# A change to a kernel

A Trainium2 kernel in raw Bass. Each change is traced through the code before it is run; then its result is given, and at the end why.

## The inputs

From the reference program:

~~~python
kernel_name = 'mk_decoder_preln_d1_seqx_r8_d90bc3'
~~~

The reference program's inputs, by name, type and shape:

~~~text
x: float32 [64, 64, 128]
ctx_1024: float32 [64, 64, 128]
L0_attn_W_DQ: float32 [128, 32]
L0_attn_b_DQ: float32 [32]
L0_attn_W_UQ: float32 [32, 1024]
L0_attn_b_UQ: float32 [1024]
L0_attn_W_DKV: float32 [128, 32]
L0_attn_b_DKV: float32 [32]
L0_attn_W_UK: float32 [32, 1024]
L0_attn_b_UK: float32 [1024]
L0_attn_W_UV: float32 [32, 1024]
L0_attn_b_UV: float32 [1024]
L0_attn_W_QR: float32 [32, 256]
L0_attn_b_QR: float32 [256]
L0_attn_W_KR: float32 [128, 32]
L0_attn_b_KR: float32 [32]
L0_attn_W_O: float32 [1024, 128]
L0_attn_b_O: float32 [128]
L0_xattn_Wg: float32 [128, 8]
L0_xattn_bg: float32 [8]
L0_xattn_W1: float32 [8, 128, 512]
L0_xattn_b1: float32 [8, 512]
L0_xattn_W2: float32 [8, 512, 128]
L0_xattn_b2: float32 [8, 128]
L0_ffn_gate_w: float32 [32, 128]
L0_ffn_gate_bias: float32 [32]
L0_ffn_w_gate: float32 [32, 64, 128]
L0_ffn_w_up: float32 [32, 64, 128]
L0_ffn_w_down: float32 [32, 128, 64]
L0_ffn_sh_gate: float32 [128, 128]
L0_ffn_sh_up: float32 [128, 128]
L0_ffn_sh_down: float32 [128, 128]
~~~

## The kernel

This version passes the check below. Parts that the changes do not touch are left out, as marked.

~~~python
import math
from contextlib import ExitStack
import concourse.bass as bass
from concourse import mybir
F32 = mybir.dt.float32
F32R = mybir.dt.float32r
U32 = mybir.dt.uint32
I32 = mybir.dt.int32
ALU = mybir.AluOpType
ACT = mybir.ActivationFunctionType
AX = mybir.AxisListType
ds = bass.ds
P = 128
T, D = 4096, 128
NT = T // P
ST = 512
NS = T // ST
TPS = ST // P
S = 64
SPT = P // S
H, DK, DC, DR = 8, 128, 32, 32
QR = DC + 1
KV = DC + DR
HP = H // 2
KR = S + QR
E1, F1 = 8, 512
FB = F1 // P
NC1 = E1 * FB
NBK = (2 * T + E1 * (ST - 1)) // ST
NCB = NBK * FB
E2, I2 = 32, 64
NP2 = E2 // 2
NC2 = NP2 + 1
# ... lines 34 to 40 stand in the diff
            cq=((-5, 0),), kvS=((-4, 0),), cqS=((-3, 0),), kvlo=((-3, 0),),
            keys=((-3, 0), (-3, 1), (-2, 2), (-2, 3)), kst=((-2, 0), (-2, 1), (-1, 2), (-1, 3)), v=((0, 0),), vh=((1, 0),))
LAG = dict(exp=1, sum=2, norm=3, pT=4, u=5, out=6, rstd=7, xs=9, scatter=10)
LEAD = 12
TAIL = 11
def head_steps(n, names):
    return [(name, (n - offset) // TPS, part) for name in names for offset, part in HEAD[name]
            if (n - offset) % TPS == 0 and 0 <= (n - offset) // TPS < NS]
SM_SCALE = 1.0 / math.sqrt(DK + DR)
HUGE = 1e30
LAG1, NB1, RB1, WB, XB, BB = 4, 6, 4, 3, 3, 6
LAG2, RB2, CB2, TB2 = 3, 4, 3, 5
SC = 4
BG = 2
# ... lines 55 to 61 left out
    def __init__(self, eng, sem, per=0):
        self.eng, self.sem, self.per, self.base, self.k = eng, sem, per, 0, 0
    def round(self, j):
        self.base, self.k = j * self.per, 0
    def done(self, ins):
        self.k += 1
        ins.then_inc(self.sem, 1)
        self.eng.wait_ge(self.sem, self.base + self.k)
    def end(self):
        assert self.k == self.per, (self.k, self.per)
def decoder_kernel(nc, x, ctx_in, W_DQ, b_DQ, W_UQ, b_UQ, W_DKV, b_DKV, W_UK, b_UK, W_UV, b_UV, W_QR, b_QR,
# ... lines 73 to 76 left out
    def row(ap):
        return ap.rearrange("(o n) -> o n", o=1)
    def col(ap):
        return ap.rearrange("(n o) -> n o", o=1)
    x_v, out_v, ctx_v = tiles(x), tiles(out), tiles(ctx_in)
    xs = nc.dram_tensor("x_sorted", (NBK * ST, D), F32, kind="Internal").ap()
# ... lines 83 to 85 left out
    with ExitStack() as stack:
        def allocator(st):
            return lambda name, shape, dt=F32: st.enter_context(nc.sbuf_tensor(name, shape, dt))
        sb = allocator(stack)
        bank = [stack.enter_context(nc.psum_tensor(f"bank{i}", [P, 512], F32)) for i in range(4)]
        score_banks = stack.enter_context(nc.psum_tensor("score_banks", [P, 2, 512], F32))
# ... lines 92 to 100 stand in the diff
        ident = sb("ident", [P, P])
        before = sb("before", [P, GR, GR])
        mhalf = sb("mhalf", [P, NT])
        meps = sb("meps", [P, TPS])
        spare = sb("spare", [P, 1])
        one = sb("one", [P, 1])
        warm = sb("warm", [P, 1])
        mv1 = sb("mv1", [P, NT, 2])
        nm1 = sb("nm1", [P, NT])
        wts = sb("wts", [P, NT, 2])
        posi = sb("posi", [P, NT, 2], U32)
# ... lines 112 to 118 stand in the diff
            kb = sb("kb", [P, HP])
            Nov = sb("Nov", [P, 2, D])
            obz = sb("obz", [P, D])
            wdqh, wdql = (sb(n, [P, KR], F32R) for n in ("wdqh", "wdql"))
            wkvh, wkvl = (sb(n, [P, 2 * KV], F32R) for n in ("wkvh", "wkvl"))
            bq = sb("bq", [KR, 1])
            bkv = sb("bkv", [2 * KV, 1])
            vf = sb("vf", [P, 2, TPS * SPT, 2, DC])
            lgt, pick, pick2, pa, pb = (sb(n, [P, NT, E1]) for n in ("lgt", "pick", "pick2", "pa", "pb"))
# ... lines 128 to 134 left out
            nblk, nexc, ninc, nbase = (sb(n, [P, E1]) for n in ("nblk", "nexc", "ninc", "nbase"))
# ... lines 136 to 182 stand in the diff
            h1h, h1l = (a(n, [P, NB1, ST], F32R) for n in ("h1h", "h1l"))
            yT = a("yT", [P, 2, ST])
# ... lines 185 to 195 stand in the diff
            accS = a("accS", [P, ST])
# ... lines 197 to 209 left out
        def gate_bank1(n):
# ... lines 211 to 220 stand in the diff
        s_xg = [sem(f"sorted_in{i}") for i in range(XB)]
        s_y = [sem(f"sorted_out{i}") for i in range(2)]
        s_sc = [sem(f"scattered{i}") for i in range(SC)]
        s_yg = [[sem(f"gathered{i}_{h}") for h in range(2)] for i in range(2)]
        s_pchain, s_dchain = sem("pool_chain"), sem("dve_chain")
        s_stat, s_rstd1 = sem("ln1_stats"), sem("ln1_rstd")
        s_ctp, s_cxT, s_lg1, s_lgt = (
            sem(n) for n in ("ctx_transposed", "ctxT", "router1_logits", "router1_logits_read"))
        s_shift, s_exp1 = sem("router1_shifted"), sem("router1_exp")
        s_picked, s_rank, s_pos, s_eb = (
# ... lines 231 to 237 stand in the diff
            "u_ps uh o_ps x1 bst mva eps rstd xs").split()}
        B = {n: sem("f1_" + n) for n in (
            "xT_ps xh xl up r hh hl dn yT yt_ps ysb w1h w1l w2h w2l").split()}
        F = {n: sem("f2_" + n) for n in (
            "up gate act rc t dn accS tp x2 cmb1 cmb bst pstat prstd pnb pxn pxT_ps fxh xT fxl lg sc cw c_ps cT "
            "chain").split()}
# ... lines 244 to 250 stand in the diff
                c = g % 4 * 4
                return [(hi[:, c:c + 4, :], lo[:, c:c + 4, :] if lo is not None else None, slice(0, 4))]
# ... lines 253 to 301 stand in the diff
                if b >= WB:
                    sp.wait_ge(B["w1l"], b - WB + 1)
                    sp.wait_ge(B["w2l"], b - WB + 1)
                if b >= BB:
                    sp.wait_ge(B["yT"], b - BB + 1)
# ... lines 307 to 325 left out
            for b in range(NBK):
                if b + XB < NBK:
                    load_sorted(b + XB)
                if b + WB < NBK:
# ... lines 330 to 335 stand in the diff
                sp.wait_ge(F["x2"], i + 1)
                sp.dma_start(out_v[:, i * TPS:(i + 1) * TPS, :], x_all[:, i * TPS:(i + 1) * TPS, :]).then_inc(s_out, 16)
            def spread_c(j):
                sp.wait_ge(F["cT"], j + 1)
                sp.dma_start(cs[j], cT[:, :]).then_inc(s_cs, 16)
                sp.wait_ge(s_cs, 16 * (j + 1))
                rows = cs[j].rearrange("(k q) t -> q k t", q=2)
                for g in range(NBG):
                    at = slice(g * BG, (g + 1) * BG)
# ... lines 345 to 359 left out
            sp.wait_ge(s_out, 16 * NS)
        @block.gpsimd
        def _(pool):
            ch = Chain(pool, s_pchain)
# ... lines 364 to 380 stand in the diff
            pool.affine_select(out=before[:, :, :], in_=before[:, :, :], compare_op=ALU.is_gt, fill=0.0,
                               base=0, pattern=[[1, GR], [-1, GR]], channel_multiplier=0).then_inc(s_consts, 1)
            pool.iota(thr[:, :], pattern=[[ST, E1]], base=0, channel_multiplier=0,
                      allow_small_or_imprecise_dtypes=True).then_inc(s_consts, 1)
            pool.iota(blk[:, :], pattern=[[1, NBK]], base=0, channel_multiplier=0,
                      allow_small_or_imprecise_dtypes=True).then_inc(s_consts, 1)
            pool.memset(onesM[:, :], 1.0).then_inc(s_consts, 1)
            ch.done(pool.memset(tri[:, :], 1.0))
# ... lines 389 to 402 stand in the diff
                pool.tensor_tensor(at, at, rden[:, n % NP, :, :].to_broadcast([P, H, S]), ALU.mult)\
                    .then_inc(A["p"], 1)
            def rstd_pair(m):
                pool.wait_ge(A["mva"], m + 1)
                at = mva[:, (m - 1) % 8:(m - 1) % 8 + 2, 1]
# ... lines 408 to 484 left out
        def _(act):
# ... lines 486 to 535 stand in the diff
                    ins.then_inc(A["xn"], 1)
            def head(name, m, part):
                q = m % 2
                if name == "xn":
                    normalise1(m, part)
                if name == "xh":
                    act.wait_ge(A["xT"], m + 1)
                    if m >= 1:
                        act.wait_ge(A["cq_ps"], m)
                    copy(xnh[:, :], bank[1][:, :]).then_inc(A["xh"], 1)
                if name == "kvS":
                    act.wait_ge(A["kv_ps"], m + 1)
                    act.activation(kvS[:, q, :], bank[2][:, :], ACT.Identity, bias=bkv[:, :])
                    act.activation(ckvD[:, q, :, :, :], bank[2][0:DC, :].rearrange("p (b s) -> p b s", s=S).unsqueeze(2)
                                   .to_broadcast([DC, TPS * SPT, 2, S]), ACT.Identity, bias=bkv[0:DC, :])\
                        .then_inc(A["kvh"], 1)
                if name == "cqS":
                    act.wait_ge(A["cq_ps"], m + 1)
                    if m >= 2:
                        act.wait_ge(A["s_ps"], (m - 1) * TPS)
                    act.activation(cq[:, q, :], bank[3][0:KR, :], ACT.Identity, bias=bq[:, :]).then_inc(A["cq"], 1)
                if name == "kst":
                    act.wait_ge(A["k_ps"], m * HP + part + 1)
                    if m >= 2 and part == 0:
                        act.wait_ge(A["s_ps"], (m - 1) * TPS)
                    act.activation(kst[:, q, part, :], bank[2 + part % 2][0:KR, :], ACT.Identity,
                                   bias=kb[0:KR, part:part + 1]).then_inc(A["kst"], 1)
                if name == "vh":
                    act.wait_ge(A["v_ps"], m + 1)
                    if m >= 2:
                        act.wait_ge(A["u_ps"], (m - 1) * TPS)
                    vp = bank[1][:, 0:TPS * SPT * DC].rearrange("p (b c) -> p b c", c=DC)
                    for j in range(2):
                        at = slice(j * S, (j + 1) * S)
                        ins = copy(vf[at, q, :, j, :], vp[at, :, :])
                    ins.then_inc(A["vh"], 1)
            act.wait_ge(s_rstd1, 1)
            def exponent(n):
                act.wait_ge(A["sm"], n + 1)
                at = sm[:, n % NP, :]
                act.activation(at, at, ACT.Exp, scale=SM_SCALE).then_inc(A["exp"], 1)
            def transposed_p(n):
                act.wait_ge(A["pT_ps"], n + 1)
                if n >= 1:
                    act.wait_ge(A["u_ps"], n)
                copy(ph[:, :], bank[6][:, :]).then_inc(A["ph"], 1)
            def values(n):
                act.wait_ge(A["u_ps"], n + 1)
                if n >= 1:
                    act.wait_ge(A["o_ps"], n)
# ... lines 586 to 600 stand in the diff
                act.wait_ge(B["xT_ps"], b + 1)
                if b >= 2:
                    act.wait_ge(B["up"], FB * (b - 1))
                copy(xh[:, b % 2, :], bank[6][:, :]).then_inc(B["xh"], 1)
# ... lines 605 to 649 left out
            def prep_c(j):
# ... lines 651 to 653 left out
                copy(cT[:, :], bank[7][0:E2, :]).then_inc(F["cT"], 1)
            def acc_out(j):
                act.wait_ge(F["dn"], (j + 1) * NC2)
# ... lines 657 to 662 stand in the diff
            prep_sc(0)
# ... lines 664 to 684 left out
        def _(dve):
            tt, ts = dve.tensor_tensor, dve.tensor_scalar
# ... lines 687 to 728 stand in the diff
                ch.done(dve.tensor_reduce(top[:, :, :], values, AX.X, ALU.max))
# ... lines 730 to 788 left out
            def head(name, m, part):
                q = m % 2
                if name == "xl":
                    dve.wait_ge(A["xh"], m + 1)
                    tt(xnl[:, :], bank[1][:, :], xnh[:, :].bitcast(F32), ALU.subtract).then_inc(A["xl"], 1)
                if name == "kvlo":
                    dve.wait_ge(A["kvh"], m + 1)
                    at = kvS[KV:2 * KV, q, :]
                    dve.scalar_tensor_tensor(at, bank[2][KV:2 * KV, :], bkv[KV:2 * KV, :], at.bitcast(F32),
                                             ALU.add, ALU.subtract).then_inc(A["kv"], 1)
# ... lines 799 to 857 left out
            for n in range(NCB):
# ... lines 859 to 862 left out
                    sorted_low(b + 1)
# ... lines 864 to 869 stand in the diff
                for c in range(2):
# ... lines 871 to 951 left out
            for i in range(NS):
                for p in range(NC2):
# ... lines 954 to 966 left out
                    else:
# ... lines 968 to 973 left out
                        tt(t_s[:, n % TB2, :], rc_s[:, m % CB2, :], bcb[:, p - 1, :], ALU.mult).then_inc(F["t"], 1)
            residual(NS - 1)
        @block.tensor
        def _(pe):
            mm = pe.matmul
# ... lines 979 to 1011 stand in the diff
                mm(dst, wqr_a[:, h, :, :].rearrange("p r c -> p (r c)"), ident[0:QR, 0:S], start=False, stop=True)
            for h in range(H):
# ... lines 1014 to 1047 stand in the diff
                return mm(dst, wl, xh, start=False, stop=stop)
            def blocks(ap, b):
                return ap.rearrange("p (c b s) -> p c b s", b=SPT, s=S)[:, :, b, :]
            def head(name, m, part):
                q = m % 2
                if name == "xT":
                    pe.wait_ge(A["xn"], m + 1)
                    if m >= 2:
                        pe.wait_ge(A["vh"], m - 1)
                    for t in range(TPS):
                        ins = transpose(bank[1][:, t * P:(t + 1) * P], xn[:, q, t, :])
# ... lines 1059 to 1064 stand in the diff
                if name == "cq":
                    if m >= 1:
                        pe.wait_ge(A["kst"], m * HP)
                    three(bank[3][0:KR, :], wdqh[:, :], wdql[:, :], xnh[:, :], xnl[:, :]).then_inc(A["cq_ps"], 1)
# ... lines 1069 to 1074 stand in the diff
                        pe.wait_ge(A["kst"], m * HP + part - 1)
                    dst = bank[2 + part % 2][0:KR, :]
# ... lines 1077 to 1085 left out
                                        ckvD[:, q, b, :, :].rearrange("p j s -> p (j s)"))
                    ins.then_inc(A["v_ps"], 1)
# ... lines 1088 to 1095 stand in the diff
                    ins = mm(bank[0][:, 0:D], uS[:, c, :], Nov[:, c, :], start=False, stop=(c == 1))
                ins.then_inc(A["o_ps"], 1)
            def transposed_p(n):
                pe.wait_ge(A["p"], n + 1)
                if n >= 1:
                    pe.wait_ge(A["ph"], n)
                for c in range(H // 2):
                    ins = transpose(bank[6][:, c * P:(c + 1) * P], sm[:, n % NP, c * P:(c + 1) * P])
                ins.then_inc(A["pT_ps"], 1)
# ... lines 1105 to 1118 left out
            def score(n):
# ... lines 1120 to 1125 left out
                for b in range(SPT):
                    at = slice(t * P + b * S, t * P + (b + 1) * S)
                    for j in range(2):
                        rows = slice(j * S, j * S + QR)
                        ins = mm(score_banks[b * S:(b + 1) * S, j, 0:HP * S].rearrange("p (k t) -> p k t", k=HP),
                                 cq[rows, m % 2, at], kst[rows, m % 2, :, at], start=True, stop=True)
# ... lines 1132 to 1137 stand in the diff
                    mm(bank[0][:, NT * E1:2 * NT * E1], onesM[:, :], chosen, start=True, stop=True).then_inc(s_rank, 1)
# ... lines 1139 to 1184 left out
            for n in range(NCB + LAG1 + 3):
# ... lines 1186 to 1190 left out
                if 0 <= n - LAG1 < NCB:
# ... lines 1192 to 1197 stand in the diff
                n, w = i * NC2 + p, weights_of(p)
                at = slice((i % 2) * ST, (i % 2 + 1) * ST)
# ... lines 1200 to 1236 left out
            def prep_c(j):
# ... lines 1238 to 1241 left out
                    ins = transpose(bank[7][0:E2, t * P:(t + 1) * P], cw[:, t, :])
# ... lines 1243 to 1248 stand in the diff
                for p in range(NC2):
# ... lines 1250 to 1285 left out
~~~

## The check

Each version is built for the chip and then run in the instruction-level simulator with its race detector on. The run must end, and the outputs must be finite and agree with the reference within bounds. A version can fail by a data race, a semaphore race, a deadlock, NaN or inf, wrong values, a read of memory that it has not written, or a refusal by the build. The simulator fills memory that was never written with NaN and refuses most reads of bytes that still belong to an earlier tile. The race detector takes semaphore waits and drains, with what follows from them, as order. Queue order serves between TensorE's matmuls and transposes, except in the row-tile case below; on another engine it does not order a compute instruction's write after an earlier compute instruction's read, whatever the distance. It also counts as data races, when nothing orders them, two engines on one PSUM bank and 32-partition quadrant, reads included; two matmuls from different row tiles of one tiling mode into one bank and quadrant; and two Pool instructions in which different Q7 cores both read or both write the same 16 partitions, the cores being counted from each operand's start partition. A wait on an engine's compute instruction covers its earlier compute instructions. Most reads of SBUF or PSUM bytes last written under another tensor's name are refused, padding included.

## Change 1, to the kernel above

~~~diff
--- before.py
+++ after.py
@@ -34,7 +34,7 @@
 GR, GE, TOPG = 8, 4, 4
 NG = NC2 // 4 * 3 + 1
 NP = 6
-RAWS = 5
+FB2 = (0, 1, 4, 5)
 SCALE2 = 2.5
 EPS = 1e-5
 HEAD = dict(xn=((-12, 0), (-11, 1), (-9, 2), (-9, 3)), xT=((-7, 0),), xh=((-6, 0),), xl=((-5, 0),), kv=((-5, 0),),
@@ -92,9 +92,6 @@
         bank += [score_banks[:, i, :] for i in range(2)]
         bank += [stack.enter_context(nc.psum_tensor(f"bank{i}", [P, 512], F32)) for i in range(6, 8)]
         x_all = sb("x_all", [P, NT, D])
-        Gh, Gl = (sb(n, [P, NC2, P], F32R) for n in ("Gh", "Gl"))
-        Uh, Ul = (sb(n, [P, NC2, P], F32R) for n in ("Uh", "Ul"))
-        Dn = sb("Dn", [P, NC2, P])
         bT = sb("bT", [P, E1, FB + 1])
         gwT = sb("gwT", [P, E2])
         gbias = sb("gbias", [P, E2])
@@ -112,7 +109,6 @@
         ebi = sb("ebi", [P, NBK], I32)
         wraw = sb("wraw", [P, WB, 2, F1])
         bcur = sb("bcur", [P, BB, FB + 1])
-        W1h, W1l, W2h, W2l = (sb(n, [P, 2, F1], F32R) for n in ("W1h", "W1l", "W2h", "W2l"))
         with ExitStack() as outer:
             sb = allocator(outer)
             GA, GB = (sb(n, [P, HP, 2, S], F32R) for n in ("GA", "GB"))
@@ -136,47 +132,44 @@
             ebf = sb("ebf", [P, NBK])
             tri = sb("tri", [P, P])
             onesM = sb("onesM", [P, P])
-            with ExitStack() as st:
-                a = allocator(st)
-                raw = a("raw", [P, RAWS, 4, P])
-                rsh = a("rsh", [P, 3, P])
-                wq_a, wk_a, wv_a = (a(n, [QR, H, DK]) for n in ("wq_a", "wk_a", "wv_a"))
-                wqr_a = a("wqr_a", [QR, H, 2, KV])
-                wo_a = a("wo_a", [P, H, D])
-                hq = a("hq", [P, H, S])
-                hkD = a("hkD", [P, H, 2, KV])
-                hkb = a("hkb", [P, H, 1])
-                hv = a("hv", [P, H, QR])
-                wdq_f, wkv_f = a("wdq_f", [P, KR]), a("wkv_f", [P, 2 * KV])
-                b1f = a("b1f", [NC1, P])
-                gwf = a("gwf", [E2, D])
-                bo_row = a("bo_row", [1, D])
-                brow, gbrow = a("brow", [1, E1]), a("gbrow", [1, E2])
-                bgb = a("bgb", [P, E1])
-                ones_r = a("ones_r", [1, P])
-                wg_a = a("wg_a", [P, E1])
-                b2r = a("b2r", [E1, D])
-                cst = wraw[:, 0:2, 0, :].rearrange("p b (t d) -> p b t d", t=TPS)
-                cxT = (hq[:, :, :].rearrange("p h c -> p (h c)"),
-                       hkD[:, 0:4, :, :].rearrange("p h r c -> p (h r c)"))
-                st6 = pick[:, :, 0:6]
-            with ExitStack() as st:
-                a = allocator(st)
-                xn = a("xn", [P, 2, TPS, D])
-                xnh, xnl = (a(n, [P, ST], F32R) for n in ("xnh", "xnl"))
-                cq = a("cq", [KR, 2, ST])
-                kvS = a("kvS", [2 * KV, 2, ST], F32R)
-                ckvD = a("ckvD", [DC, 2, TPS * SPT, 2, S])
-                kst = a("kst", [KR, 2, HP, ST])
-                smax, ssum, rden = (a(n, [P, NP, H, 1]) for n in ("smax", "ssum", "rden"))
-                sm = a("sm", [P, NP, H * S])
-                ph = a("ph", [P, H * S])
-                uS = a("uS", [P, 2, P])
-                st6a = a("st6a", [P, 2, 6])
-                mva = a("mva", [P, 8, 2])
-                xsb = a("xsb", [P, SC, D])
+            a = sb
+            ctxb = a("ctxb", [P, NS, TPS, P])
+            cxT = a("cxT", [P, 2, ST])
+            wq_a, wk_a, wv_a = (a(n, [QR, H, DK]) for n in ("wq_a", "wk_a", "wv_a"))
+            wqr_a = a("wqr_a", [QR, H, 2, KV])
+            wo_a = a("wo_a", [P, H, D])
+            hq = a("hq", [P, H, S])
+            hkD = a("hkD", [P, H, 2, KV])
+            hkb = a("hkb", [P, H, 1])
+            hv = a("hv", [P, H, QR])
+            wdq_f, wkv_f = a("wdq_f", [P, KR]), a("wkv_f", [P, 2 * KV])
+            b1f = a("b1f", [NC1, P])
+            gwf = a("gwf", [E2, D])
+            bo_row = a("bo_row", [1, D])
+            brow, gbrow = a("brow", [1, E1]), a("gbrow", [1, E2])
+            bgb = a("bgb", [P, E1])
+            ones_r = a("ones_r", [1, P])
+            wg_a = a("wg_a", [P, E1])
+            b2r = a("b2r", [E1, D])
+            st6 = pick[:, :, 0:6]
+            xn = a("xn", [P, 2, TPS, D])
+            xnh, xnl = (a(n, [P, ST], F32R) for n in ("xnh", "xnl"))
+            cq = a("cq", [KR, 2, ST])
+            kvS = a("kvS", [2 * KV, 2, ST], F32R)
+            ckvD = a("ckvD", [DC, 2, TPS * SPT, 2, S])
+            kst = a("kst", [KR, 2, HP, ST])
+            smax, ssum, rden = (a(n, [P, NP, H, 1]) for n in ("smax", "ssum", "rden"))
+            sm = a("sm", [P, NP, H * S])
+            ph = a("ph", [P, H * S])
+            uS = a("uS", [P, 2, P])
+            st6a = a("st6a", [P, 2, 6])
+            mva = a("mva", [P, 8, 2])
+            xsb = a("xsb", [P, SC, D])
+        late = stack.enter_context(ExitStack())
+        bcb = allocator(late)("bcb", [P, NP2, ST])
         with ExitStack() as st:
             a = allocator(st)
+            W1h, W1l, W2h, W2l = (a(n, [P, 2, F1], F32R) for n in ("W1h", "W1l", "W2h", "W2l"))
             xg = a("xg", [P, XB, TPS, D])
             xh, xl = (a(n, [P, 2, ST], F32R) for n in ("xh", "xl"))
             r1 = a("r1", [P, RB1, ST])
@@ -185,11 +178,13 @@
             ysb = a("ysb", [P, 2, TPS, D])
         with ExitStack() as st:
             a = allocator(st)
+            Gh, Gl = (a(n, [P, NC2, P], F32R) for n in ("Gh", "Gl"))
+            Uh, Ul = (a(n, [P, NC2, P], F32R) for n in ("Uh", "Ul"))
+            Dn = a("Dn", [P, NC2, P])
             yg = a("yg", [P, 2, TPS, 2, D])
             fxh, fxl = (a(n, [P, 2 * ST], F32R) for n in ("fxh", "fxl"))
             cT = a("cT", [E2, ST])
             cw = a("cw", [P, TPS, E2])
-            bcb = a("bcb", [P, NP2, ST])
             r_s = a("r_s", [P, RB2, ST])
             rc_s = a("rc_s", [P, CB2, ST])
             t_s = a("t_s", [P, TB2, ST])
@@ -211,10 +206,11 @@
             return bank[(0, 1, 4, 5)[n % 4]]
         def sem(name):
             return stack.enter_context(nc.semaphore(name))
-        s_small, s_xin, s_rsh = (sem(n) for n in ("small_in", "x_in", "raw_shared_in"))
-        s_raw = [sem(f"raw_in{i}") for i in range(RAWS)]
-        s_ctx = [sem(f"ctx_in{i}") for i in range(2)]
-        s_consts = sem("consts")
+        s_small, s_heads, s_proj, s_split = (sem(n) for n in ("small_in", "heads_in", "proj_in", "split_in"))
+        s_xin = [sem(f"x_in{i}") for i in range(2)]
+        s_late = sem("f2_weights_in")
+        s_ctx = [sem(f"ctx_in{i}") for i in range(NS)]
+        s_ident, s_consts = sem("ident"), sem("consts")
         s_zsrc, s_zero = sem("zeros_made"), sem("scratch_zeroed")
         s_w = [sem(f"expert_in{i}") for i in range(WB)]
         s_b = [sem(f"expert_bias_in{i}") for i in range(BB)]
@@ -231,7 +227,7 @@
             sem(n) for n in ("router1_picked", "router1_ranks", "router1_positions", "block_experts"))
         s_rows, s_rowsS = sem("rows_spread"), sem("rows_read")
         s_hps, s_hT, s_gps, s_G = (sem(n) for n in ("heads_transposed", "hT", "absorbed", "absorbed_read"))
-        s_gsplit, s_orow = sem("attn_weights_split"), sem("orow")
+        s_gsplit, s_gb, s_orow = sem("attn_weights_split"), sem("keys_low"), sem("orow")
         s_f2ps, s_f2h, s_f2l = sem("f2_transposed"), sem("f2_high"), sem("f2_low")
         A = {n: sem("at_" + n) for n in (
             "xn xb xT xh xl kv_ps kvh kv cq_ps cq k_ps kst v_ps vh s_ps max sm exp sum rden p pT_ps ph "
@@ -244,7 +240,8 @@
         s_cs = sem("c_rows_out")
         s_bc = [sem(f"c_broadcast{g}") for g in range(4)]
         s_out = sem("out_done")
-        N_SMALL = 16 * (4 + 3 + 2 + 2 + 2 + 4 + 4 + 7)
+        N_SMALL = 16 * (2 + 4 + 7)
+        NX, N_CONSTS = 8, 9
         def f2_dst(g):
             if g < NG - 1:
                 hi, lo = ((Gh, Gl), (Uh, Ul), (Dn, None))[g // 4]
@@ -253,49 +250,50 @@
             return [(hi[:, NP2:NC2, :], lo[:, NP2:NC2, :] if lo is not None else None, slice(n, n + 1))
                     for n, (hi, lo) in enumerate(((Gh, Gl), (Uh, Ul), (Dn, None)))]
         def f2_bank(g):
-            return bank[6 + g % 2][:, :].rearrange("p (a b) -> p a b", a=4)
+            return bank[FB2[g % 4]][:, :].rearrange("p (a b) -> p a b", a=4)
+        def f2_raw(g):
+            return bcb[:, g, :].rearrange("p (a b) -> p a b", a=4)
         def apart(dve):
             dve.memset(spare[:, :], 0.0)
         block = stack.enter_context(nc.Block())
         @block.sync
         def _(sp):
+            def load_x(part):
+                t = (slice(0, NX), slice(NX, NT))[part]
+                sp.dma_start(x_all[:, t, :], x_v[:, t, :]).then_inc(s_xin[part], 16)
             def load_ctx(i):
-                sp.dma_start(cst[:, i % 2, :, :], ctx_v[:, i * TPS:(i + 1) * TPS, :]).then_inc(s_ctx[i % 2], 16)
-            def load_raw(g):
-                w, e = (w_gate, w_up, w_down)[g // 4], slice(g % 4 * 8, g % 4 * 8 + 8)
-                if g < 8:
-                    dst, src = raw[:, g % RAWS, :, :], w[e].rearrange("e i h -> (e i) h").rearrange(
-                        "(j p) h -> p j h", p=P)
-                else:
-                    dst = raw[:, g % RAWS, :, :].rearrange("p b h -> p (b h)").rearrange("p (e i) -> p e i", e=8)
-                    src = w[e].rearrange("e h i -> h e i")
-                sp.dma_start(dst, src).then_inc(s_raw[g % RAWS], 16)
-            for g in range(RAWS):
-                load_raw(g)
-            for g in range(RAWS, NG - 1):
-                sp.wait_ge(s_f2ps, g - RAWS + 1)
-                load_raw(g)
-                if g == 6:
-                    for k in range(2):
-                        t = slice(k * NT // 2, (k + 1) * NT // 2)
-                        sp.dma_start(x_all[:, t, :], x_v[:, t, :]).then_inc(s_xin, 16)
-                if g == 8:
-                    for dst, w in ((wq_a, W_UQ), (wk_a, W_UK), (wv_a, W_UV)):
-                        sp.dma_start(dst[0:DC, :, :], w.rearrange("c (h k) -> c h k", h=H)).then_inc(s_small, 16)
-                    sp.dma_start(wo_a[:, :, :], W_O.rearrange("(h k) d -> k h d", h=H)).then_inc(s_small, 16)
-                if g == 10:
-                    for n, sh in enumerate((sh_gate, sh_up, sh_down)):
-                        sp.dma_start(rsh[:, n, :], sh).then_inc(s_rsh, 16)
-                    load_ctx(0)
-                    load_ctx(1)
+                sp.dma_start(ctxb[:, i, :, :], ctx_v[:, i * TPS:(i + 1) * TPS, :]).then_inc(s_ctx[i], 16)
+            for dst, w in ((wq_a, W_UQ), (wk_a, W_UK), (wv_a, W_UV)):
+                sp.dma_start(dst[0:DC, :, :], w.rearrange("c (h k) -> c h k", h=H)).then_inc(s_heads, 16)
+            load_x(0)
+            load_ctx(0)
+            for r in range(2):
+                sp.dma_start(wqr_a[0:DC, :, r, DC:KV], W_QR.rearrange("c (h r) -> c h r", h=H)).then_inc(s_proj, 16)
+            load_ctx(1)
+            for r in range(2):
+                sp.dma_start(wqr_a[DC:QR, :, r, DC:KV], b_QR.rearrange("(o h r) -> o h r", o=1, h=H))\
+                    .then_inc(s_proj, 16)
+            sp.dma_start(wo_a[:, :, :], W_O.rearrange("(h k) d -> k h d", h=H)).then_inc(s_proj, 16)
+            for i in range(2, 4):
+                load_ctx(i)
+            load_x(1)
+            for i in range(4, NS):
+                load_ctx(i)
             sp.wait_ge(s_zsrc, 1)
             sp.dma_start(xs_v.rearrange("b p t d -> p b (t d)"),
                          wraw[:, WB - 1, 0, :].unsqueeze(1).to_broadcast([P, NBK, F1])).then_inc(s_zero, 16)
-            for i in range(2, NS):
-                sp.wait_ge(s_ctp, i - 1)
-                load_ctx(i)
-            sp.wait_ge(s_ctp, NS)
             sp.wait_ge(s_eb, 1)
+            def load_raw(g):
+                if g == NG - 1:
+                    for n, sh in enumerate((sh_gate, sh_up, sh_down)):
+                        sp.dma_start(f2_raw(g)[:, n, :], sh).then_inc(s_late, 16)
+                    return
+                w, e = (w_gate, w_up, w_down)[g // 4], slice(g % 4 * 8, g % 4 * 8 + 8)
+                if g < 8:
+                    dst, src = f2_raw(g), w[e].rearrange("e i h -> (e i) h").rearrange("(j p) h -> p j h", p=P)
+                else:
+                    dst, src = bcb[:, g, :].rearrange("p (e i) -> p e i", e=8), w[e].rearrange("e h i -> h e i")
+                sp.dma_start(dst, src).then_inc(s_late, 16)
             def load_expert(b):
                 if b == WB - 1:
                     sp.wait_ge(s_zero, 16)
@@ -330,6 +328,8 @@
                     load_expert(b + WB)
                 if b >= 2:
                     store_sorted(b - 2)
+                if 4 <= b < 4 + NG:
+                    load_raw(b - 4)
             for b in range(NBK - 2, NBK):
                 store_sorted(b)
             def store_out(i):
@@ -364,17 +364,30 @@
             def split(high, low, src):
                 ch.done(pool.tensor_scalar(high, src, 1.0, 0.0, ALU.mult, ALU.add))
                 return pool.tensor_tensor(low, src, high.bitcast(F32), ALU.subtract)
+            ch.done(pool.memset(ident[:, :], 0.0))
+            pool.affine_select(out=ident[:, :], in_=ident[:, :], compare_op=ALU.not_equal, fill=1.0, base=0,
+                               pattern=[[-1, P]], channel_multiplier=1).then_inc(s_ident, 1)
             pool.memset(wqr_a[:, :, :, 0:DC], 0.0).then_inc(s_consts, 1)
             pool.memset(hq[:, :, :], 0.0)
             pool.memset(hkD[:, :, :, :], 0.0).then_inc(s_consts, 1)
+            pool.memset(meps[:, :], EPS)
+            pool.memset(mhalf[:, :], -0.5)
+            pool.memset(one[:, :], 1.0)
+            pool.memset(wdq_f[:, DC:S], 0.0)
+            pool.memset(wraw[:, WB - 1, 0, :], 0.0).then_inc(s_zsrc, 1)
+            ch.done(pool.memset(wdq_f[:, S + DC:KR], 0.0))
+            def rstd1(part):
+                pool.wait_ge(s_stat, part + 1)
+                t = (slice(0, NX), slice(NX, NT))[part]
+                ch.done(pool.tensor_scalar(mv1[:, t, 1:2], mv1[:, t, 1:2], EPS, 1.0, ALU.add, ALU.mult))
+                ch.done(pool.tensor_tensor(mv1[:, t, 1], mv1[:, t, 1], mhalf[:, t], ALU.pow))
+                ch.done(pool.tensor_tensor(nm1[:, t], mv1[:, t, 0], mv1[:, t, 1], ALU.mult))
+                pool.tensor_scalar(nm1[:, t], nm1[:, t], -1.0, 0.0, ALU.mult, ALU.add).then_inc(s_rstd1, 1)
+            pool.wait_ge(s_split, 16 * 4)
+            split(wdqh[:, :], wdql[:, :], wdq_f[:, :])
+            split(wkvh[:, :], wkvl[:, :], wkv_f[:, :]).then_inc(s_gsplit, 1)
+            rstd1(0)
             pool.memset(ones_r[:, :], 1.0).then_inc(s_consts, 1)
-            pool.memset(wraw[:, WB - 1, 0, :], 0.0).then_inc(s_zsrc, 1)
-            pool.memset(meps[:, :], EPS).then_inc(s_consts, 1)
-            pool.memset(mhalf[:, :], -0.5).then_inc(s_consts, 1)
-            ch.done(pool.memset(one[:, :], 1.0))
-            ch.done(pool.memset(ident[:, :], 0.0))
-            pool.affine_select(out=ident[:, :], in_=ident[:, :], compare_op=ALU.not_equal, fill=1.0, base=0,
-                               pattern=[[-1, P]], channel_multiplier=1).then_inc(s_consts, 1)
             pool.iota(rev[:, :], pattern=[[-1, E1]], base=E1, channel_multiplier=0,
                       allow_small_or_imprecise_dtypes=True).then_inc(s_consts, 1)
             ch.done(pool.memset(before[:, :, :], 1.0))
@@ -389,14 +402,7 @@
             pool.affine_select(out=tri[:, :], in_=tri[:, :], compare_op=ALU.is_gt, fill=0.0, base=0,
                                pattern=[[1, P]], channel_multiplier=-1).then_inc(s_consts, 1)
             pool.memset(vf[:, :, :, :, :], 0.0)
-            pool.wait_ge(s_stat, 1)
-            ch.done(pool.tensor_scalar(mv1[:, :, 1:2], mv1[:, :, 1:2], EPS, 1.0, ALU.add, ALU.mult))
-            ch.done(pool.tensor_tensor(mv1[:, :, 1], mv1[:, :, 1], mhalf[:, :], ALU.pow))
-            ch.done(pool.tensor_tensor(nm1[:, :], mv1[:, :, 0], mv1[:, :, 1], ALU.mult))
-            pool.tensor_scalar(nm1[:, :], nm1[:, :], -1.0, 0.0, ALU.mult, ALU.add).then_inc(s_rstd1, 1)
-            pool.wait_ge(s_small, N_SMALL)
-            split(wdqh[:, :], wdql[:, :], wdq_f[:, :])
-            split(wkvh[:, :], wkvl[:, :], wkv_f[:, :]).then_inc(s_gsplit, 1)
+            rstd1(1)
             def normalise_p(n):
                 pool.wait_ge(A["rden"], n + 1)
                 at = sm[:, n % NP, :].rearrange("p (h t) -> p h t", h=H)
@@ -486,50 +492,57 @@
             def copy(dst, src):
                 return act.activation(dst, src, ACT.Copy)
             for dst, b in ((wq_a, b_UQ), (wk_a, b_UK), (wv_a, b_UV)):
-                act.dma_start(dst[DC:QR, :, :], b.rearrange("(o h k) -> o h k", o=1, h=H)).then_inc(s_small, 16)
+                act.dma_start(dst[DC:QR, :, :], b.rearrange("(o h k) -> o h k", o=1, h=H)).then_inc(s_heads, 16)
             wkv_v = wkv_f[:, :].rearrange("p (r k) -> p r k", r=2)
-            small = [(wdq_f[:, 0:DC], W_DQ),
-                     (wdq_f[:, S:S + DC], W_DQ),
-                     (wkv_v[:, :, 0:DC], W_DKV.unsqueeze(1).to_broadcast([P, 2, DC])),
-                     (wkv_v[:, :, DC:KV], W_KR.unsqueeze(1).to_broadcast([P, 2, DR]))]
-            small += [(bq[r * S:r * S + DC, :], col(b_DQ)) for r in range(2)]
+            for dst, src in ((wdq_f[:, 0:DC], W_DQ), (wdq_f[:, S:S + DC], W_DQ),
+                             (wkv_v[:, :, 0:DC], W_DKV.unsqueeze(1).to_broadcast([P, 2, DC])),
+                             (wkv_v[:, :, DC:KV], W_KR.unsqueeze(1).to_broadcast([P, 2, DR]))):
+                act.dma_start(dst, src).then_inc(s_split, 16)
+            small = [(wg_a[:, :], Wg)]
             small += [(bkv[r * KV:r * KV + DC, :], col(b_DKV)) for r in range(2)]
             small += [(bkv[r * KV + DC:(r + 1) * KV, :], col(b_KR)) for r in range(2)]
-            small += [(wqr_a[0:DC, :, r, DC:KV], W_QR.rearrange("c (h r) -> c h r", h=H)) for r in range(2)]
-            small += [(wqr_a[DC:QR, :, r, DC:KV], b_QR.rearrange("(o h r) -> o h r", o=1, h=H)) for r in range(2)]
-            small += [(wg_a[:, :], Wg), (bo_row[:, :], row(b_O)),
-                      (brow[:, :], row(bg)), (gbrow[:, :], row(gate_bias)),
+            small += [(bq[r * S:r * S + DC, :], col(b_DQ)) for r in range(2)]
+            small += [(brow[:, :], row(bg)), (bo_row[:, :], row(b_O)), (gbrow[:, :], row(gate_bias)),
                       (b1f[:, :], b1.rearrange("e (b p) -> (e b) p", p=P)), (gwf[:, :], gate_w), (b2r[:, :], b2)]
             for dst, src in small:
                 act.dma_start(dst, src).then_inc(s_small, 16)
-            act.wait_ge(s_rows, 1)
-            copy(gbias[:, :], bank[7][:, 64:64 + E2])
-            copy(bgb[:, :], bank[7][:, 128:128 + E1])
-            copy(bT[:, :, 0:FB], bank[6][:, 0:NC1].rearrange("p (e c) -> p e c", c=FB))
-            copy(bT[:, :, FB:FB + 1], bank[6][:, 192:192 + E1].unsqueeze(2))
-            copy(gwT[:, :], bank[6][:, 128:128 + E2]).then_inc(s_rowsS, 1)
             heads = [bank[3 + n][:, 0:H * QR].rearrange("p (h c) -> p h c", h=H) for n in range(3)]
             act.wait_ge(s_hps, 1)
-            act.wait_ge(s_consts, 12)
+            act.wait_ge(s_consts, 2)
             copy(hq[:, :, 0:QR], heads[0]).then_inc(s_hT, 1)
             act.wait_ge(s_hps, 2)
             copy(hkb[:, :, :], heads[1][:, :, DC:QR])
             copy(hkD[:, :, :, 0:DC], heads[1][:, :, 0:DC].unsqueeze(2).to_broadcast([P, H, 2, DC])).then_inc(s_hT, 1)
             act.wait_ge(s_hps, 3)
             copy(hv[:, :, :], heads[2]).then_inc(s_hT, 1)
+            def context(i):
+                act.wait_ge(s_ctp, i + 1)
+                if i >= 2:
+                    act.wait_ge(s_lg1, i - 1)
+                copy(cxT[:, i % 2, :], bank[i % 2][:, :]).then_inc(s_cxT, 1)
+            context(0)
+            context(1)
             act.wait_ge(s_gps, 1)
             copy(GA[:, :, :, :].rearrange("p k j c -> p j k c"),
                  bank[3][:, :].rearrange("p (j k c) -> p j k c", j=2, k=HP)).then_inc(s_G, 1)
             copy(kb[:, :], bank[4][:, 0:HP]).then_inc(s_G, 1)
+            context(2)
             act.wait_ge(s_gps, 2)
             copy(Nov[:, :, :], bank[7][:, 0:2 * D].rearrange("p (k d) -> p k d", k=2)).then_inc(s_G, 1)
-            for i in range(NS):
-                act.wait_ge(s_ctp, i + 1)
-                copy(cxT[i % 2], bank[i % 2][:, :]).then_inc(s_cxT, 1)
+            for i in range(3, NS):
+                context(i)
+            act.wait_ge(s_rows, 1)
+            copy(bgb[:, :], bank[6][:, 48:48 + E1]).then_inc(s_rowsS, 1)
+            copy(gbias[:, :], bank[6][:, 64:64 + E2])
+            copy(bT[:, :, 0:FB], bank[6][:, 0:NC1].rearrange("p (e c) -> p e c", c=FB))
+            copy(bT[:, :, FB:FB + 1], bank[6][:, 192:192 + E1].unsqueeze(2))
+            copy(gwT[:, :], bank[6][:, 128:128 + E2]).then_inc(s_rowsS, 1)
             def normalise1(m, t):
                 if m >= 2 and t == 0:
                     act.wait_ge(A["xT"], m - 1)
                 at = m * TPS + t
+                if at == NX:
+                    act.wait_ge(s_rstd1, 2)
                 ins = act.activation(xn[:, m % 2, t, :], x_all[:, at, :], ACT.Identity, bias=nm1[:, at:at + 1],
                                      scale=mv1[:, at, 1:2])
                 if t == TPS - 1:
@@ -586,15 +599,15 @@
                 copy(uS[:, :, :], bank[7][:, 0:2 * P].rearrange("p (k t) -> p k t", t=P)).then_inc(A["uh"], 1)
             act.wait_ge(s_rstd1, 1)
             for n in range(-LEAD, NT + TAIL):
+                for step in head_steps(n, ("vh", "kst", "kvS", "cqS", "xh", "xn")):
+                    head(*step)
+                if 0 <= n - LAG["pT"] < NT:
+                    transposed_p(n - LAG["pT"])
                 if 0 <= n - LAG["exp"] < NT:
                     exponent(n - LAG["exp"])
                 if n == 3:
                     act.wait_ge(s_shift, 1)
                     act.activation(second[:, :, :], second[:, :, :], ACT.Exp).then_inc(s_exp1, 1)
-                for step in head_steps(n, ("vh", "kst", "kvS", "cqS", "xh", "xn")):
-                    head(*step)
-                if 0 <= n - LAG["pT"] < NT:
-                    transposed_p(n - LAG["pT"])
                 if 0 <= n - LAG["u"] < NT:
                     values(n - LAG["u"])
             def sorted_high(b):
@@ -657,6 +670,11 @@
                 if j >= 1:
                     act.wait_ge(F["tp"], j)
                 copy(accS[:, :], bank[6][:, :]).then_inc(F["accS"], 1)
+            for g in (*range(8), NG - 1):
+                act.wait_ge(s_f2ps, g + 1)
+                for hi, lo, part in f2_dst(g):
+                    ins = copy(hi, f2_bank(g)[:, part, :])
+                ins.then_inc(s_f2h, 1)
             act.activation(warm[:, :], one[:, :], ACT.Sigmoid)
             normalise(0)
             prep_x(0)
@@ -687,42 +705,27 @@
             ch = Chain(dve, s_dchain)
             dve.memset(obz[:, :], 0.0)
             dve.memset(GB[KV:P, :, :, :].bitcast(F32), 0.0)
-            dve.memset(wdq_f[:, DC:S], 0.0)
-            dve.memset(wdq_f[:, S + DC:KR], 0.0)
             dve.memset(bq[KR - 1:KR, :], 1.0)
             ch.done(dve.memset(bq[DC:S, :], 0.0))
             dve.memset(bq[DC:QR, :], 1.0)
-            for g in range(NG):
-                dve.wait_ge(s_f2ps, g + 1)
-                for hi, lo, part in f2_dst(g):
-                    ins = dve.tensor_copy(hi, f2_bank(g)[:, part, :])
-                if g // 4 == 2:
-                    ins.then_inc(s_f2l, 1)
-                    continue
-                ins.then_inc(s_f2h, 1)
-                dve.wait_ge(s_f2h, g + 1 if g < 8 else 9)
-                for hi, lo, part in f2_dst(g):
-                    if lo is not None:
-                        ins = tt(lo, f2_bank(g)[:, part, :], hi.bitcast(F32), ALU.subtract)
-                ins.then_inc(s_f2l, 1)
-            for t in range(NT):
-                if t == 0:
-                    dve.wait_ge(s_xin, 16 * 2)
-                ins = dve.bn_stats(st6[:, t, :], x_all[:, t, :])
-            ch.done(ins)
-            for t in range(NT):
-                ins = dve.bn_aggr(mv1[:, t, :], st6[:, t, :])
-            ins.then_inc(s_stat, 1)
+            for part, tiles_ in enumerate((range(0, NX), range(NX, NT))):
+                dve.wait_ge(s_xin[part], 16)
+                for t in tiles_:
+                    ins = dve.bn_stats(st6[:, t, :], x_all[:, t, :])
+                ch.done(ins)
+                for t in tiles_:
+                    ins = dve.bn_aggr(mv1[:, t, :], st6[:, t, :])
+                ins.then_inc(s_stat, 1)
             dve.wait_ge(s_G, 1)
             tt(GB[0:KV, :, :, :].rearrange("p k j c -> p j k c"),
                bank[3][0:KV, :].rearrange("p (j k c) -> p j k c", j=2, k=HP),
-               GA[0:KV, :, :, :].rearrange("p k j c -> p j k c").bitcast(F32), ALU.subtract).then_inc(s_gsplit, 1)
+               GA[0:KV, :, :, :].rearrange("p k j c -> p j k c").bitcast(F32), ALU.subtract).then_inc(s_gb, 1)
             dve.wait_ge(s_small, N_SMALL)
-            dve.wait_ge(s_gps, 2)
-            tt(obz[0:1, :], bank[6][0:1, 256:256 + D], bo_row[:, :], ALU.add).then_inc(s_orow, 1)
+            dve.wait_ge(s_G, 3)
+            tt(obz[0:1, :], bank[7][0:1, 256:256 + D], bo_row[:, :], ALU.add).then_inc(s_orow, 1)
             dve.wait_ge(s_rowsS, 1)
             dve.wait_ge(s_lg1, NS)
-            tt(lgt[:, :, :], bank[2][:, 0:NT * E1].rearrange("p (t e) -> p t e", t=NT),
+            tt(lgt[:, :, :], bank[5][:, 0:NT * E1].rearrange("p (t e) -> p t e", t=NT),
                bgb[:, :].unsqueeze(1).to_broadcast([P, NT, E1]), ALU.add).then_inc(s_lgt, 1)
             rev_b = rev[:, :].unsqueeze(1).to_broadcast([P, NT, E1])
             def first_of(dst, values, top, k):
@@ -864,6 +867,17 @@
                 dve.wait_ge(B["hh"], n + 1)
                 tt(h1l[:, n % NB1, :], r1[:, n % RB1, :], h1h[:, n % NB1, :].bitcast(F32), ALU.subtract)\
                     .then_inc(B["hl"], 1)
+            for g in range(NG):
+                dve.wait_ge(s_f2ps, g + 1)
+                if g // 4 == 2:
+                    for hi, lo, part in f2_dst(g):
+                        ins = dve.tensor_copy(hi, f2_bank(g)[:, part, :])
+                else:
+                    dve.wait_ge(s_f2h, g + 1 if g < 8 else 9)
+                    for hi, lo, part in f2_dst(g):
+                        if lo is not None:
+                            ins = tt(lo, f2_bank(g)[:, part, :], hi.bitcast(F32), ALU.subtract)
+                ins.then_inc(s_f2l, 1)
             pc = Chain(dve, F["chain"])
             def combine(j, h):
                 dve.wait_ge(s_yg[j % 2][h], 64 * (j // 2 + 1))
@@ -979,33 +993,30 @@
             def transpose(dst, src):
                 n = src.shape[0]
                 return pe.transpose(dst, src, ident[0:n, 0:n])
-            pe.wait_ge(s_consts, 12)
-            for g in range(NG):
-                if g < NG - 1:
-                    pe.wait_ge(s_raw[g % RAWS], 16 * (g // RAWS + 1))
-                else:
-                    pe.wait_ge(s_rsh, 16 * 3)
-                if g >= 2:
-                    pe.wait_ge(s_f2l, g - 1)
-                if g < NG - 1:
-                    for c in range(4):
-                        ins = transpose(f2_bank(g)[:, c, :], raw[:, g % RAWS, c, :])
-                else:
-                    for c in range(3):
-                        ins = transpose(f2_bank(g)[:, c, :], rsh[:, c, :])
-                ins.then_inc(s_f2ps, 1)
-            pe.wait_ge(s_small, N_SMALL)
-            pe.wait_ge(s_f2l, NG)
-            for at, r in ((64, gbrow), (128, brow)):
-                mm(bank[7][:, at:at + r.shape[1]], ones_r[:, :], r[:, :], start=True, stop=True)
-            transpose(bank[6][:, 0:NC1], b1f[:, :])
-            transpose(bank[6][:, 192:192 + E1], b2r[:, :])
-            transpose(bank[6][:, 128:128 + E2], gwf[:, :]).then_inc(s_rows, 1)
+            pe.wait_ge(s_ident, 1)
+            pe.wait_ge(s_heads, 16 * 6)
             for n, w in enumerate((wq_a, wk_a, wv_a)):
                 for h in range(H):
                     ins = transpose(bank[3 + n][:, h * QR:(h + 1) * QR], w[:, h, :])
                 ins.then_inc(s_hps, 1)
+            def context(i):
+                pe.wait_ge(s_ctx[i], 16)
+                if i >= 2:
+                    pe.wait_ge(s_cxT, i - 1)
+                for t in range(TPS):
+                    ins = transpose(bank[i % 2][:, t * P:(t + 1) * P], ctxb[:, i, t, :])
+                ins.then_inc(s_ctp, 1)
+            def logits1(i):
+                pe.wait_ge(s_cxT, i + 1)
+                for t in range(TPS):
+                    at = (i * TPS + t) * E1
+                    ins = mm(bank[5][:, at:at + E1], cxT[:, i % 2, t * P:(t + 1) * P], wg_a[:, :], start=True, stop=True)
+                ins.then_inc(s_lg1, 1)
+            context(0)
+            context(1)
             pe.wait_ge(s_hT, 3)
+            pe.wait_ge(s_consts, 2)
+            pe.wait_ge(s_proj, 16 * 5)
             for h in range(H):
                 dst = bank[3][:, h * S:(h + 1) * S]
                 mm(dst, hkD[:, h, :, :].rearrange("p r c -> p (r c)"), hq[:, h, :], start=True, stop=False)
@@ -1014,34 +1025,25 @@
                 j, k = h // HP, h % HP
                 ins = mm(bank[4][j * S:(j + 1) * S, k:k + 1], hq[:, h, :], hkb[:, h, :], start=True, stop=True)
             ins.then_inc(s_gps, 1)
-            pe.wait_ge(s_rowsS, 1)
+            pe.wait_ge(s_small, N_SMALL)
+            logits1(0)
+            context(2)
             for h in range(H):
                 mm(bank[7][h % 4 * DC:(h % 4 + 1) * DC, h // 4 * D:(h // 4 + 1) * D], hv[:, h, 0:DC], wo_a[:, h, :],
                    start=True, stop=True)
             for h in range(H):
-                ins = mm(bank[6][0:1, 256:256 + D], hv[:, h, DC:QR], wo_a[:, h, :], start=(h == 0), stop=(h == H - 1))
+                ins = mm(bank[7][0:1, 256:256 + D], hv[:, h, DC:QR], wo_a[:, h, :], start=(h == 0), stop=(h == H - 1))
             ins.then_inc(s_gps, 1)
-            def context(i):
-                pe.wait_ge(s_ctx[i % 2], 16 * (i // 2 + 1))
-                if i >= 2:
-                    pe.wait_ge(s_cxT, i - 1)
-                for t in range(TPS):
-                    ins = transpose(bank[i % 2][:, t * P:(t + 1) * P], cst[:, i % 2, t, :])
-                ins.then_inc(s_ctp, 1)
-            context(0)
-            for i in range(NS):
-                if i + 1 < NS:
-                    context(i + 1)
-                pe.wait_ge(s_cxT, i + 1)
-                for t in range(TPS):
-                    at = (i * TPS + t) * E1
-                    ins = mm(bank[2][:, at:at + E1], cxT[i % 2][:, t * P:(t + 1) * P], wg_a[:, :],
-                             start=True, stop=True)
-                ins.then_inc(s_lg1, 1)
-            pe.wait_ge(s_orow, 1)
-            pe.wait_ge(s_G, 3)
-            pe.wait_ge(s_lgt, 1)
-            pe.wait_ge(s_gsplit, 2)
+            for i in range(1, NS):
+                logits1(i)
+                if i + 2 < NS:
+                    context(i + 2)
+            pe.wait_ge(s_consts, N_CONSTS)
+            for at, r in ((64, gbrow), (48, brow)):
+                mm(bank[6][:, at:at + r.shape[1]], ones_r[:, :], r[:, :], start=True, stop=True)
+            transpose(bank[6][:, 0:NC1], b1f[:, :])
+            transpose(bank[6][:, 192:192 + E1], b2r[:, :])
+            transpose(bank[6][:, 128:128 + E2], gwf[:, :]).then_inc(s_rows, 1)
             def three(dst, wh, wl, xh, xl, start=True, stop=True):
                 mm(dst, wh, xh, start=start, stop=False)
                 mm(dst, wh, xl, start=False, stop=False)
@@ -1059,6 +1061,8 @@
                     ins.then_inc(A["xT"], 1)
                 if name == "kv":
                     pe.wait_ge(A["xl"], m + 1)
+                    if m == 0:
+                        pe.wait_ge(s_gsplit, 1)
                     if m >= 1:
                         pe.wait_ge(A["kst"], (m - 1) * HP + 3)
                     three(bank[2][:, :], wkvh[:, :], wkvl[:, :], xnh[:, :], xnl[:, :]).then_inc(A["kv_ps"], 1)
@@ -1069,6 +1073,8 @@
                 if name == "keys":
                     if part == 0:
                         pe.wait_ge(A["kv"], m + 1)
+                        if m == 0:
+                            pe.wait_ge(s_gb, 1)
                     if part == 1:
                         pe.wait_ge(A["cq"], m + 1)
                     if part >= 2:
@@ -1088,8 +1094,12 @@
             def output(n):
                 if n == 0:
                     pe.wait_ge(s_pos, 1)
+                    pe.wait_ge(s_orow, 1)
+                    pe.wait_ge(s_G, 3)
                 else:
                     pe.wait_ge(A["x1"], n)
+                for c in range(3):
+                    mm(bank[0][:, (c + 1) * D:(c + 2) * D], tri[:, :], onesM[:, :], start=True, stop=True)
                 pe.wait_ge(A["uh"], n + 1)
                 mm(bank[0][:, 0:D], onesM[:, :], obz[:, :], start=True, stop=False)
                 for c in range(2):
@@ -1132,6 +1142,7 @@
                 ins.then_inc(A["s_ps"], 1)
             for n in range(-LEAD, NT + TAIL):
                 if n == 0:
+                    pe.wait_ge(s_lgt, 1)
                     pe.wait_ge(s_picked, 1)
                     chosen = lgt[:, :, :].rearrange("p t e -> p (t e)")
                     mm(bank[0][:, 0:NT * E1], tri[:, :], chosen, start=True, stop=True)
@@ -1192,6 +1203,13 @@
                     expert_down(n - LAG1)
                 if c == 1 and 0 <= b - 2 < NBK:
                     to_tokens1(b - 2)
+            pe.wait_ge(s_late, 16 * (NG - 1 + 3))
+            for g in range(NG):
+                if g >= 4:
+                    pe.wait_ge(s_f2l, g - 3)
+                for c in range(4 if g < NG - 1 else 3):
+                    ins = transpose(f2_bank(g)[:, c, :], f2_raw(g)[:, c, :])
+                ins.then_inc(s_f2ps, 1)
             def weights_of(p):
                 return NP2 if p == 0 else p - 1
             def up_product(i, p):
@@ -1243,6 +1261,7 @@
                 ins.then_inc(F["c_ps"], 1)
             prep_x(0)
             prep_logits(0)
+            pe.wait_ge(s_f2l, NG)
             up_product(0, 0)
             prep_c(0)
             for i in range(NS):
~~~

### Trace

1. Hunks in order.
- RAWS goes; FB2 = (0, 1, 4, 5) is added.
- Gh, Gl, Uh, Ul and Dn move into the last scope, W1h..W2l into the expert scope.
- Setup and attention tensors become simultaneous; ctxb and cxT are new. bcb moves to `late`, below both later scopes.
- Semaphores split: s_heads, s_proj, s_split, s_xin[2], s_late, s_ctx[8], s_ident, s_gb. N_SMALL changes and N_CONSTS = 9.
- SP: new load order; f2 weights load at b = 4..16 into bcb.
- Pool: ident first, wdq_f memsets, rstd1 in two parts.
- ACT: DMA order, context interleaved, row copies from bank 6, exponent later in its iteration, f2 high copies after the expert phase.
- DVE: two-part statistics, obz from bank 7, logits from bank 5, f2 low after the experts.
- PE: new setup order, three extra matmuls into bank 0 in `output`, f2 transposes after the experts.

2. Counts. s_heads: 3 from SP plus 3 from ACT, wait 16*6. s_proj: 2+2+1, wait 16*5. s_split: 4, wait 16*4. Small: wg 1, bkv 4, bq 2, then brow, bo, gbrow, b1f, gwf, b2r, so 13 = 2+4+7. s_late: 12 groups plus 3 shared DMAs, `16 * (NG - 1 + 3)` with NG = 13. Each wait takes its full total, so no partial DMA count is relied on.

3. N_CONSTS. The increments are wqr_a, hkD, ones_r, rev, before, thr, blk, onesM, tri: nine. The first two are wqr_a and hkD (hq rides before hkD), which is what ACT and PE need at `wait_ge(s_consts, 2)`. DVE reads rev after `wait_ge(s_rowsS, 1)`; ACT's copy waits s_rows, which PE raises after N_CONSTS. Ordered.

4. Does Pool's vf memset still precede ACT's vh? It now sits after rstd1(0). ACT waits `s_rstd1, 2` when at == 8, that is m = 2, t = 0, n = -4. vh(0) runs at n = 1. rstd1(1) follows the memset in Pool and its increment covers it. The same wait covers statistics for tiles 8 to 31; tiles 0 to 7 need only the first increment.

5. wdq_f: Pool zeroes columns 32..63 and 96, the DMAs fill the rest. `ch.done` on the last memset covers mhalf and the others before split and rstd1. PE waits s_gsplit 1 in kv for m = 0. cq at m = 0 has no wait for xl or the split, so it rests on kv preceding it; it lacked an xl wait before too, so kv preceding it is what its data already needs.

6. Context ring. PE: context 0, 1; projections; logits1(0); context(2); Nov group; then logits1(1), context(3) and so on. ACT: copies 0, 1; GA, kb; copy 2 needs s_ctp 3 and s_lg1 1, both issued before gps 2. Copy 3 needs lg1 2 and ctp 4, both behind gps 2 and logits1(1). Last trip: copy 7 needs lg1 6; PE issues context(7) after logits1(5), whose s_cxT 6 is already possible. No cycle. ctxb has eight separate slots.

7. Setup banks. Bank 5 holds hv's source until `s_hT, 3`; logits come after that. DVE reads bank 5, and PE waits s_lgt at n = 0 before the printed rank matmuls. Bank 3 is read by ACT, then DVE after s_G 1; the next PE write, cq(0), follows A["xl"], a later DVE instruction. Bank 7: ACT reads, then DVE after s_G 3, so the readers do not collide. PE next writes it for values(0), whose chain p, rden lies behind the DVE read. Bank 6 rows: columns 0:32, 48:56, 64:96, 128:160, 192:200, disjoint. Its next write waits p(0), behind exp(0), behind ACT's copies.

8. Accumulation in bank 7. The Nov products use start=True in each 32-partition quadrant and are complete at once. The bias row at columns 256:384 opens its group after them. The Trainium skill's PSUM page says start clears bits and not data, so Nov survives.

9. Extra matmuls in `output`. They write bank 0 columns 128..511 with start and stop, before the real group's own start at columns 0..127. Thus no open group is cleared. At n = 0 they follow s_pos; at n >= 1 they follow x1, DVE's read of the former result. tri and onesM are [P, P] and were ordered by N_CONSTS. The values are never read.

10. ACT reorder. At iteration n it may first wait for k_ps, v_ps and pT_ps(n-4). pT(n-4) needs exp(n-4), issued at ACT's n-3. DVE's sum lags exp by one iteration. The DVE and PE loop bodies are partly left out; nothing printed makes PE's iteration n need exp(n-1). At n = 3 the router exponential also moves behind heads, which PE supplies without s_exp1 in any printed line.

11. bcb over the attention tensors. SP writes slot 0 at b = 4, after `store_sorted(b - 2)` has waited for block 2's result. That result comes from sorted rows, hence after the last scatter and PE's whole attention queue. The extent is 13 slots of 2048 B, within 16. NBK = 12280 // 512 = 23, so b = 16 is reached.

12. Could early W1h writes hit live attention data? The expert scope starts 32768 B above the outer base, W1h..W2l taking 16384 B. The outer tensors before ctxb come to about 20 KiB, and ctxb through b2r another 52 KiB. So these buffers lie over ctxb, cxT and wq_a-like setup data, not xn or sm. The split code is left out; the printed xg and h1 users depend on the scattered rows.

13. Last scope against expert scope. Gh..Dn take 5 * 8704 = 43520 B, over W, xg, xh, xl, r1 and the start of h1h. ysb sits at 67584..71680, so a store still in flight is not touched by them. ACT waits s_f2ps, and PE's completion covers every matmul that read W and h1. r1 readers finish before hl. r_s and rc_s reach ysb bytes, but only after gathered rows, hence after the stores.

14. f2 ring. PE g waits s_f2l g-3 for g >= 4; DVE raises it after ACT's read of the same bank, by s_f2h. g = 8..11 is DVE only. g = 12 waits s_f2l 9, ACT then makes s_f2h 9, and DVE follows. Loads of Dn and shared parts match f2_dst. The first four writes find gate banks 0, 1, 4, 5 free, since downs follow their reads through hl. up_product waits `s_f2l, NG`. bcb is rewritten by spread_c only after cT, later than these transposes on PE.

15. DVE statistics: `ch.done(ins)` precedes each bn_aggr, and part 1 touches other tiles than Pool reads. pick is reused only after a later chained reduce. Space: roughly 128 KiB outer plus some 30 KiB permanent, well below 208 KiB.

16. Weighing: no printed line yields a failure. The riskiest new access is the bcb load over attention bytes, closed by `store_sorted(b - 2)` before `load_raw(b - 4)`; next is the early W1h split in omitted code. A race there is the main remaining risk. The forecast is a pass.

Verdict before the run: it passes the check (chance of passing: 80 in 100).

### Result

The version passed the check. It also gave the right result on a Trainium2 chip.

## Why change 1 passed

A near version failed with a data race:

~~~text
RaceCondition: Single-core race (core 0)
READ(wdq_f) without proper synchronization with prior op WRITE(wdq_f) which is Pool instruction #14, but this READ is only synchronized with Pool instructions through #5.
Prior Instruction I-1043 :  PL Memset out=[dt.float32@wdq_f_set+32:[[97, 128], [1, 32]]] mode=Const constant=0 
[cut]
~~~

From that version to this one:

~~~diff
--- before.py
+++ after.py
@@ -375,6 +375,6 @@
             pool.memset(one[:, :], 1.0)
             pool.memset(wdq_f[:, DC:S], 0.0)
-            pool.memset(wdq_f[:, S + DC:KR], 0.0)
             pool.memset(wraw[:, WB - 1, 0, :], 0.0).then_inc(s_zsrc, 1)
+            ch.done(pool.memset(wdq_f[:, S + DC:KR], 0.0))
             def rstd1(part):
                 pool.wait_ge(s_stat, part + 1)
~~~

The change moves the zeroing of `wdq_f` from the Vector engine to Pool and puts `split(wdqh[:, :], wdql[:, :], wdq_f[:, :])` soon after it. Formerly `wait_ge(s_stat, 1)` stood before the split. `s_stat` is raised by a later Vector instruction than the two memsets, so that wait covered them. Now Pool's `wait_ge(s_split, 16 * 4)` covers only DMAs, into the other columns of `wdq_f` and into `wkv_f`.

What orders the zeros is `ch.done(pool.memset(wdq_f[:, S + DC:KR], 0.0))`. It waits on the last memset of the group, and by the check's stated rule a wait covers that engine's earlier instructions: `wdq_f[:, DC:S]`, `meps`, `mhalf` and `one` too.

The near version had no such wait. Its message names the Pool memset at `wdq_f_set+32`, 32 elements wide, which is `wdq_f[:, DC:S]`, and says that the read knows Pool only through #5. The reader is not named; it is likely the split's first `tensor_scalar`. Moving the memset last and chaining it is the whole difference.

The Trainium skill's GPSIMD page describes stale reads where another core wrote the partitions. Here both operands likely start at partition 0, so each core would read its own. Chip harm of the near version is not run.

The trace in hindsight. The forecast was right. Step 5 decided it: `ch.done` on the last memset covers the earlier ones before the split. It justified this for mhalf "and the others", without saying that `s_split` alone would leave the zeros unordered.

Step 12's "another 52 KiB" is false: `ctxb` through `b2r` as printed sum to 51,876 B, 50.7 KiB; its conclusion stands. Steps 10 and 12 rested partly on left-out lines: the DVE and PE loop bodies and the early W1h split. The simulator pass shows no race or deadlock there for the checker, and the chip run gave the right result.

To carry over. When initialising writes move to the engine that later reads them, and a removed wait had covered them, check that a completion wait on the last such write or on a later compute instruction of that engine, or an explicit drain, stands before the first read; here a wait on the DMAs that fill neighbouring columns does not order them.
